# A change to a kernel

A Trainium2 kernel in Tile for eight cores. Each change is traced through the code before it is run; then its result is given, and at the end why.

## The inputs

From the reference program:

~~~python
kernel_name = 'mk_xattn_seq_d1_seqx_r4_dbc7b7'
~~~

The reference program's inputs, by name, type and shape, before any split over the cores:

~~~text
x: bfloat16 [16, 128, 320]
ctx_2048: bfloat16 [16, 128, 512]
L0_xattn_to_q_w: bfloat16 [320, 320]
L0_xattn_to_k_w: bfloat16 [512, 320]
L0_xattn_to_v_w: bfloat16 [512, 320]
L0_xattn_to_k_object_w: bfloat16 [512, 320]
L0_xattn_to_v_object_w: bfloat16 [512, 320]
L0_xattn_to_k_others_w: bfloat16 [512, 320]
L0_xattn_to_v_others_w: bfloat16 [512, 320]
L0_xattn_to_k_ip_w: bfloat16 [512, 320]
L0_xattn_to_v_ip_w: bfloat16 [512, 320]
L0_xattn_to_out_w: bfloat16 [320, 320]
L0_xattn_to_out_b: bfloat16 [320]
~~~

## The kernel

This version passes the check below.

~~~python
import concourse.bass as bass
from concourse import mybir
from concourse.libnrt import (
    PhysicalAddress,
    get_dma_mask_from_physical,
    logical_to_physical_core_id,
)
BF = mybir.dt.bfloat16
F32 = mybir.dt.float32
I32 = mybir.dt.int32
U32 = mybir.dt.uint32
AF = mybir.ActivationFunctionType
ALU = mybir.AluOpType
AX = mybir.AxisListType
ET = mybir.EngineType
ALL = [list(range(8))]
MESH = ("core_a", "core_b", "hbm")
SAFE = -1.0
LO = [0, 77, 120, 124, 128]
SMALL = ["L0_xattn_to_k_object_w", "L0_xattn_to_k_others_w",
         "L0_xattn_to_v_object_w", "L0_xattn_to_v_others_w"]
def _tiles():
    out = []
    for g in (0, 1):
        out.append([[(j, 2 * g + ii, e, 8 * j + 2 * (2 * g + ii) + e, 4 * j + 2 * ii + e)
                     for j in (0, 1) for e in (0, 1)] for ii in (0, 1)])
    out.append([[(2, 2 + ii, e, 16 + 2 * ii + e, 2 * ii + e) for e in (0, 1)] for ii in (0, 1)])
    return out
TILES = _tiles()
def input_shard_spec():
    spec = {"x": (MESH, None, None)}
    for n in SMALL:
        spec[n] = (None, MESH)
    return spec
def kernel(tc, ins, outs):
    nc = tc.nc
    out = outs[0]
    x, ctx = ins["x"], ins["ctx_2048"]
    W = {k: ins["L0_xattn_" + k] for k in
         ("to_q_w", "to_k_w", "to_v_w", "to_k_ip_w", "to_v_ip_w", "to_out_w", "to_out_b")}
    with tc.manual_schedule(), \
            tc.tile_pool(name="c", bufs=1) as cp, tc.tile_pool(name="w", bufs=4) as wp, \
            tc.tile_pool(name="zs", bufs=4, space=bass.MemoryType.PSUM) as zs, \
            tc.tile_pool(name="zo", bufs=2, space=bass.MemoryType.PSUM) as zo, \
            tc.tile_pool(name="zm", bufs=2, space=bass.MemoryType.PSUM) as zm:
        T = lambda name, shape, dt=BF: cp.tile([128] + shape, dt, name=name)
        S = lambda shape, dt=F32: zs.tile([128] + shape, dt, tag="s", name="s")
        O = lambda shape, dt=F32: zo.tile([128] + shape, dt, tag="o", name="o")
        M = lambda shape, dt=F32: zm.tile([128] + shape, dt, tag="m", name="m")
        ctxs = T("ctxs", [512])
        nc.scalar.dma_start(out=ctxs[:], in_=ctx[:, 77:85, :])
        wsm = T("wsm", [4, 4, 40])
        for m, n in enumerate(SMALL):
            [nc.sync, nc.scalar][m % 2].dma_start(out=wsm[:, m], in_=ins[n].rearrange("(p j) d -> p j d", j=4))
        pid = nc.sync.partition_id()
        ct = T("ct", [2, 512])
        nc.sync.dma_start(out=ct[:], in_=ctx[bass.ds(pid * 2, 2), :, :].rearrange("b t c -> t b c"))
        xs = T("xs", [2, 320])
        nc.scalar.dma_start(out=xs[:], in_=x.rearrange("b t c -> t b c"))
        wq = cp.tile([80, 4, 320], BF, name="wq")
        nc.scalar.dma_start(out=wq[:], in_=W["to_q_w"].rearrange("(p j) d -> p j d", j=4))
        wkt, wki, wvt, wvi = [T(n, [4, 320]) for n in ("to_k_w", "to_k_ip_w", "to_v_w", "to_v_ip_w")]
        def loadw(t, name):
            nc.sync.dma_start(out=t[:], in_=W[name].rearrange("(p j) d -> p j d", j=4))
        loadw(wkt, "to_k_w")
        loadw(wki, "to_k_ip_w")
        warm = T("warm", [1], F32)
        nc.gpsimd.memset(warm[:], 0.0)
        pmf = T("pmf", [128], I32)
        nc.gpsimd.iota(pmf[:], [[-1, 128]], base=0, channel_multiplier=1)
        nc.scalar.activation(warm[:], warm[:], AF.Exp)
        wz = T("wz", [512])
        nc.vector.memset(wz[:].bitcast(U32), 0)
        wps = M([512])
        def spin(n, cols=512):
            for _ in range(n):
                nc.tensor.matmul(wps[:, 0:cols], wz[:, 0:128], wz[:, 0:cols], start=True, stop=True)
        kvs = T("kvs", [2, 2, 320])
        nc.vector.memset(kvs[:].rearrange("p a b c -> p (a b c)").bitcast(U32), 0)
        ident = T("ident", [128])
        nc.vector.tensor_scalar(ident[:], pmf[:], 0, None, op0=ALU.is_equal)
        pidx = pmf[:, 0:1]
        pb = T("pb", [2], I32)
        nc.vector.tensor_scalar(pb[:, 0:1], pidx, 4, None, op0=ALU.bitwise_and)
        nc.vector.tensor_scalar(pb[:, 1:2], pidx, 16, None, op0=ALU.bitwise_and)
        msk = T("msk", [4], F32)
        nc.vector.tensor_scalar(msk[:, 0:1], pb[:, 0:1], 0, None, op0=ALU.is_equal)
        nc.vector.tensor_scalar(msk[:, 1:2], pb[:, 0:1], 4, None, op0=ALU.is_equal)
        nc.vector.tensor_scalar(msk[:, 2:3], pb[:, 1:2], 0, None, op0=ALU.is_equal)
        nc.vector.tensor_scalar(msk[:, 3:4], pb[:, 1:2], 16, None, op0=ALU.is_equal)
        cti = T("cti", [4, 2, 128])
        nc.vector.memset(cti[:].rearrange("p a b c -> p (a b c)").bitcast(U32), 0)
        vb = T("vb", [2, 20, 4, 16])
        nc.vector.memset(vb[:].rearrange("p a b c d -> p (a b c d)").bitcast(U32), 0)
        on = T("on", [2, 3, 4, 128])
        nc.gpsimd.memset(on[:, :, 2, :, 64:128], 0.0)
        ot = T("ot", [2, 3, 128])
        nc.gpsimd.memset(ot[64:128, :, 2], 1.0)
        gat = T("gat", [8, 2, 320])
        ctsT = T("ctsT", [4, 128])
        ctT = T("ctT", [4, 2, 77])
        xt = cp.tile([80, 4, 2, 128], BF, name="xt")
        fidx = T("fidx", [128], I32)
        nc.gpsimd.iota(fidx[:], [[1, 128]], base=0, channel_multiplier=0)
        ones = T("ones", [128])
        nc.gpsimd.memset(ones[:], 1.0)
        si = T("si", [6], I32)
        nc.gpsimd.iota(si[:], [[-4, 6]], base=128, channel_multiplier=1)
        negT = T("negT", [2, 128])
        nc.gpsimd.memset(negT[:], 0.0)
        spin(5)
        tp = O([4, 128], BF)
        for j in range(4):
            nc.tensor.transpose(tp[:, j], ctxs[:, j::4], ident[:])
        nc.vector.tensor_copy(ctsT[:], tp[:])
        ge = T("ge", [5], F32)
        for s, lo in enumerate(LO):
            nc.vector.tensor_scalar(ge[:, s:s + 1], pidx, lo, None, op0=ALU.is_ge)
        seg = T("seg", [4], F32)
        nc.vector.tensor_tensor(seg[:], ge[:, 0:4], ge[:, 1:5], op=ALU.subtract)
        segb = T("segb", [4])
        nc.vector.tensor_copy(segb[:], seg[:])
        hp = T("hp", [129], I32)
        nc.vector.tensor_scalar(hp[:, 0:128], fidx[:], 4, None, op0=ALU.logical_shift_right)
        nc.vector.tensor_scalar(hp[:, 128:129], pidx, 4, None, op0=ALU.logical_shift_right)
        hpf = T("hpf", [1], F32)
        nc.vector.tensor_copy(hpf[:], hp[:, 128:129])
        blk = T("blk", [128])
        nc.vector.tensor_scalar(blk[:], hp[:, 0:128], hpf[:], None, op0=ALU.is_equal)
        spin(2)
        sp = O([4, 40])
        for j in range(4):
            nc.tensor.matmul(sp[:], ctsT[:, j], wsm[:, :, j], start=j == 0, stop=j == 3)
        stmp = T("stmp", [2, 40], F32)
        ssb = T("ssb", [2, 40])
        nc.vector.tensor_scalar(stmp[:], sp[:, 0::2], msk[:, 0:1], None, op0=ALU.mult)
        nc.vector.scalar_tensor_tensor(ssb[:], sp[:, 1::2], msk[:, 1:2], stmp[:],
                                       op0=ALU.mult, op1=ALU.add)
        with tc.collective(replica_groups=ALL, shared_outs=[kvs[:]], sems=1) as cc:
            tot = 0
            for w in (0, 1):
                tot += cc.remote_dma_broadcast_einops(
                    kvs[120:128, w].rearrange("q b (R d) -> q b R d", R=8), ssb[:, w],
                    remote_sem=cc.sems[0], rearrange="R (S b q) d -> S q b R d",
                    sizes={"b": 2, "q": 8})
            cc.wait_inc(cc.sems[0], tot, acquire=[kvs[:]])
        nc.vector.tensor_copy(wvt[:, 0, 0:1], ssb[:, 0, 0:1])
        loadw(wvt, "to_v_w")
        loadw(wvi, "to_v_ip_w")
        wo = T("wo", [3, 320])
        for j in (0, 1):
            nc.sync.dma_start(out=wo[64 * j:64 * j + 64, 0:2],
                              in_=W["to_out_w"][128 * j:128 * j + 128].rearrange("(g r) c -> r g c", g=2))
        nc.sync.dma_start(out=wo[0:64, 2], in_=W["to_out_w"][256:320])
        nc.sync.dma_start(out=wo[64:65, 2], in_=W["to_out_b"][:].unsqueeze(0))
        for b in (0, 1):
            xp = S([4, 128], BF)
            for j in range(4):
                nc.tensor.transpose(xp[0:80, j], xs[:, b, j::4], ident[:])
            nc.scalar.copy(xt[:, :, b], xp[0:80])
        spin(1)
        for b in (0, 1):
            tp = S([4, 128], BF)
            for j in range(4):
                nc.tensor.transpose(tp[:, j], ct[:, b, j::4], ident[:])
            nc.vector.tensor_copy(ctT[:, :, b], tp[:, :, 0:77])
            nc.scalar.copy(cti[:, :, b, 77:120], tp[:, :, 85:128])
        qT = T("qT", [3, 2, 128])
        amax = T("amax", [6], F32)
        kT = T("kT", [3, 2, 128])
        ke = [[T("ke%d%d" % (j, e), [2, 128]) for e in (0, 1)] for j in range(3)]
        for j in range(3):
            lo = min(128 * j, 192)
            qp = [O, O, M][j]([2, 128])
            for c in range(4):
                nc.tensor.matmul(qp[:], wq[:, c, lo:lo + 128], xt[:, c], start=c == 0, stop=c == 3)
            nc.scalar.copy(qT[:, j], qp[:])
            nc.vector.tensor_reduce(amax[:, j:j + 1], qT[:, j], axis=AX.XY, op=ALU.max, apply_absolute_value=True)
        sm = T("sm", [6], I32)
        nc.vector.tensor_scalar(sm[:], si[:], 31, None, op0=ALU.bitwise_and)
        ind = T("ind", [6, 128])
        for s in range(4):
            nc.vector.tensor_scalar(ind[:, :, LO[s]:LO[s + 1]],
                                    sm[:].unsqueeze(2).broadcast_to([128, 6, LO[s + 1] - LO[s]]),
                                    s, None, op0=ALU.is_equal)
        kps = [S([2, 128]) for j in range(3)]
        for w, rhs, lo_, hi_ in ((wkt, ctT[:], 0, 77), (wki, cti[:, :, :, 77:120], 77, 120)):
            for j in range(3):
                lo = min(128 * j, 192)
                for c in range(4):
                    nc.tensor.matmul(kps[j][:, :, lo_:hi_], w[:, c, lo:lo + 128], rhs[:, c],
                                     start=c == 0, stop=c == 3)
        for j in range(3):
            lo = min(128 * j, 192)
            for b in (0, 1):
                nc.tensor.matmul(kps[j][:, b, 120:128], kvs[:, 0, b, lo:lo + 128], ident[:, 120:128],
                                 start=True, stop=True)
            nc.scalar.copy(kT[:, j], kps[j][:])
            if j < 2:
                for e in (0, 1):
                    nc.vector.tensor_scalar(ke[j][e][:], kT[:, j], msk[:, 2 + e:3 + e], None, op0=ALU.mult)
        def vproj(s, b, ring, evac):
            m = 77 if s == 0 else 128
            vp = ring([20, 16])
            for c in range(4):
                nc.tensor.matmul(vp[0:m], [ctT, cti][s][:, c, b, 0:m], [wvt, wvi][s][:, c],
                                 start=c == 0, stop=c == 3)
            evac(vb[0:m, b, :, s], vp[0:m])
        steps = [(b, g) for b in (0, 1) for g in range(3)]
        pt, st = {}, {}
        osb = T("osb", [2, 320])
        def scores(n, shift):
            b, g = steps[n]
            st[n] = [S([4, 128]) for ii in (0, 1)]
            for k in range(len(TILES[g][0])):
                for ii in (0, 1):
                    j, i, e, h, slot = TILES[g][ii][k]
                    r = slice(32 * i, 32 * i + 32)
                    nc.tensor.matmul(st[n][ii][:, k], ke[j][e][r, b], qT[r, j, b], start=True, stop=not shift)
                    if shift:
                        nc.tensor.matmul(st[n][ii][:, k], ind[r, 2 * j + e], negT[r, b], start=False, stop=True)
        def expo(n):
            m = len(TILES[steps[n][1]][0])
            if n not in pt:
                pt[n] = wp.tile([128, 2, 4, 128], BF, tag="pt", name="pt")
            for ii in (0, 1):
                nc.scalar.activation(pt[n][:, ii, 0:m], st[n][ii][:, 0:m], AF.Exp, scale=0.25)
        def maxima(b):
            negm = T("negm%d" % b, [4, 8, 4])
            nc.vector.memset(negm[:], 0.0)
            for banks in TILES:
                for heads in banks:
                    sq = S([4, 128])
                    for k, (j, i, e, h, slot) in enumerate(heads):
                        r = slice(32 * i, 32 * i + 32)
                        nc.tensor.matmul(sq[:, k], qT[r, j, b], ke[j][e][r, b], start=True, stop=True)
                    n, i, t = len(heads), heads[0][1], 2 * heads[0][0]
                    for s in range(4):
                        nc.vector.tensor_reduce(negm[:, i, t:t + n, s], sq[:, 0:n, LO[s]:LO[s + 1]],
                                                axis=AX.X, op=ALU.max, negate=True)
            tp = M([128], BF)
            nc.tensor.transpose(tp[:], negm[:].rearrange("p i s t -> p (i s t)"), ident[:])
            nc.vector.tensor_copy(negT[:, b], tp[:])
        def pv(n):
            b, g = steps[n]
            m = 2 * len(TILES[g][0])
            lt = M([8, 4])
            heads = [(ii, k) + TILES[g][ii][k][3:] for ii in (0, 1) for k in range(m // 2)]
            for ii, k, h, slot in heads:
                nc.tensor.matmul(lt[:, slot], pt[n][:, ii, k], segb[:], start=True, stop=True)
            rl = wp.tile([128, 8, 4], F32, tag="rl", name="rl")
            nc.vector.reciprocal(rl[:, 0:m], lt[:, 0:m])
            o = O([8, 4, 16])
            for ii, k, h, slot in heads:
                nc.tensor.matmul(o[:, slot], pt[n][:, ii, k], vb[:, b, h], start=True, stop=True)
            nc.vector.tensor_tensor(
                on[:, b, g, :, 0:16 * m].rearrange("p s (h d) -> p h s d", d=16), o[:, 0:m],
                rl[:, 0:m].unsqueeze(3).broadcast_to([128, m, 4, 16]), op=ALU.mult)
        def comb(n):
            b, g = steps[n]
            op = M([128])
            for s in range(4):
                nc.tensor.matmul(op[:], on[:, b, g, s], ident[:], start=s == 0, stop=s == 3)
            m = 128 if g < 2 else 64
            nc.scalar.copy(ot[0:m, b, g], op[0:m])
        fp = {}
        def proj(b, g):
            if g < 0:
                fp[b] = [S([160]) for c in (0, 1)]
            for c in (0, 1):
                cs = slice(160 * c, 160 * c + 160)
                if g < 0:
                    nc.tensor.matmul(fp[b][c][:], ident[:], xs[:, b, cs], start=True, stop=False)
                    continue
                m = 128 if g < 2 else 65
                nc.tensor.matmul(fp[b][c][:], ot[0:m, b, g], wo[0:m, g, cs], start=False, stop=g == 2)
                if g == 2:
                    [nc.vector.tensor_copy, nc.scalar.copy][c](osb[:, b, cs], fp[b][c][:])
        for b in (0, 1):
            for s in (2, 3):
                nc.gpsimd.tensor_scalar(vb[96:128, b, :, s],
                                        kvs[96:128, 1, b].rearrange("p (h d) -> p h d", d=16),
                                        seg[96:128, s:s + 1], None, op0=ALU.mult)
        vproj(0, 0, O, nc.scalar.copy)
        scores(0, False)
        expo(0)
        nc.vector.tensor_reduce(amax[:, 3:6], kT[:].rearrange("p j b k -> p j (b k)"), axis=AX.X, op=ALU.max,
                                apply_absolute_value=True)
        aprod = T("aprod", [3])
        nc.vector.tensor_tensor(aprod[:], amax[:, 0:3], amax[:, 3:6], op=ALU.mult)
        for e in (0, 1):
            nc.vector.tensor_scalar(ke[2][e][:], kT[:, 2], msk[:, 2 + e:3 + e], None, op0=ALU.mult)
        scores(1, False)
        expo(1)
        vproj(1, 0, O, nc.vector.tensor_copy)
        bnd = M([8])
        nc.tensor.matmul(bnd[:, 0:3], blk[:], aprod[:], start=True, stop=True)
        ok = T("ok", [3])
        nc.vector.tensor_scalar(ok[:], bnd[:, 0:3], 4.0 * SAFE, None, op0=ALU.is_le)
        vproj(0, 1, M, nc.vector.tensor_copy)
        cnt = M([1])
        for j in range(3):
            nc.tensor.matmul(cnt[:], ones[:], ok[:, j:j + 1], start=j == 0, stop=j == 2)
        cnti = T("cnti", [1], I32)
        nc.vector.tensor_copy(cnti[:], cnt[:])
        scores(2, False)
        expo(2)
        pv(0)
        safe = nc.values_load(cnti[0:1, 0:1], engines=(ET.PE, ET.Activation, ET.DVE), min_val=0, max_val=384)
        with tc.If(safe < 384, preferred_fallthrough_block=False):
            for b in (0, 1):
                maxima(b)
            for n in range(3):
                scores(n, True)
                expo(n)
            pv(0)
        scores(3, True)
        expo(3)
        pv(1)
        scores(4, True)
        vproj(1, 1, M, nc.vector.tensor_copy)
        comb(0)
        expo(4)
        pv(2)
        scores(5, True)
        comb(1)
        expo(5)
        pv(3)
        comb(2)
        pv(4)
        for g in range(-1, 3):
            proj(0, g)
        comb(3)
        pv(5)
        proj(1, -1)
        proj(1, 0)
        comb(4)
        proj(1, 1)
        comb(5)
        proj(1, 2)
        with tc.collective(replica_groups=ALL, shared_outs=[gat[:]], sems=4) as cc:
            for arm in tc.SwitchCoreId([ET.Pool], n=128):
                rank = arm.logical % 8
                phys = lambda r: logical_to_physical_core_id(arm.logical - rank + r, arm.node_id_4)
                dst = phys(0)
                pa_ = PhysicalAddress.from_phys(dst, node_id=arm.node_id_4)
                for b in (0, 1):
                    if rank:
                        cc.remote_dma(gat[:, rank, b], osb[:, b], remote_sem=cc.sems[2 * b + rank // 4],
                                      dma_engine_mask=get_dma_mask_from_physical(phys(rank), dst),
                                      pid=pa_.pnc, routing_id=pa_.rid)
                if rank == 0:
                    cc.wait_entry_barrier(synchronizes=[gat[:]])
                    for b in (0, 1):
                        for f, ranks in enumerate((range(1, 4), range(4, 8))):
                            n = sum(bin(get_dma_mask_from_physical(phys(r), dst)).count("1") for r in ranks)
                            cc.wait_inc(cc.sems[2 * b + f], n, acquire=[gat[:, ranks[0]:ranks[-1] + 1, b]])
        ov = out[:, :, :].rearrange("(r b) t c -> b t r c", b=2)
        with tc.If(pid == 0):
            for b in (0, 1):
                nc.sync.dma_start(out=ov[b][:, 0], in_=osb[:, b])
                for lo, hi in ((1, 4), (4, 8)):
                    nc.sync.dma_start(out=ov[b][:, lo:hi], in_=gat[:, lo:hi, b])
~~~

## The check

Each version is built for the chip and then run in the instruction-level simulator with its race detector on. The run must end, and the outputs must be finite and agree with the reference within bounds. A version can fail by a data race, a semaphore race, a deadlock, NaN or inf, wrong values, a read of memory that it has not written, or a refusal by the build. The simulator fills memory that was never written with NaN and refuses most reads of bytes that still belong to an earlier tile. Tile gives a tile its slot at its first write; tiles of one tag take their slots in the order in which the code first writes them, while other ready work may be reordered; a deadlock over slots is found when the kernel is built.

## Change 1, to the kernel above

~~~diff
--- before.py
+++ after.py
@@ -199,13 +199,18 @@
             if j < 2:
                 for e in (0, 1):
                     nc.vector.tensor_scalar(ke[j][e][:], kT[:, j], msk[:, 2 + e:3 + e], None, op0=ALU.mult)
+        vp = {}
         def vproj(s, b, ring, evac):
             m = 77 if s == 0 else 128
-            vp = ring([20, 16])
+            vp[s, b] = ring([20, 16])
             for c in range(4):
-                nc.tensor.matmul(vp[0:m], [ctT, cti][s][:, c, b, 0:m], [wvt, wvi][s][:, c],
+                nc.tensor.matmul(vp[s, b][0:m], [ctT, cti][s][:, c, b, 0:m], [wvt, wvi][s][:, c],
                                  start=c == 0, stop=c == 3)
-            evac(vb[0:m, b, :, s], vp[0:m])
+            if evac is not None:
+                vevac(s, b, evac)
+        def vevac(s, b, evac):
+            m = 77 if s == 0 else 128
+            evac(vb[0:m, b, :, s], vp[s, b][0:m])
         steps = [(b, g) for b in (0, 1) for g in range(3)]
         pt, st = {}, {}
         osb = T("osb", [2, 320])
@@ -288,32 +293,33 @@
                                 apply_absolute_value=True)
         aprod = T("aprod", [3])
         nc.vector.tensor_tensor(aprod[:], amax[:, 0:3], amax[:, 3:6], op=ALU.mult)
-        for e in (0, 1):
-            nc.vector.tensor_scalar(ke[2][e][:], kT[:, 2], msk[:, 2 + e:3 + e], None, op0=ALU.mult)
         scores(1, False)
         expo(1)
-        vproj(1, 0, O, nc.vector.tensor_copy)
         bnd = M([8])
         nc.tensor.matmul(bnd[:, 0:3], blk[:], aprod[:], start=True, stop=True)
         ok = T("ok", [3])
         nc.vector.tensor_scalar(ok[:], bnd[:, 0:3], 4.0 * SAFE, None, op0=ALU.is_le)
-        vproj(0, 1, M, nc.vector.tensor_copy)
+        vproj(1, 0, O, None)
         cnt = M([1])
         for j in range(3):
             nc.tensor.matmul(cnt[:], ones[:], ok[:, j:j + 1], start=j == 0, stop=j == 2)
         cnti = T("cnti", [1], I32)
         nc.vector.tensor_copy(cnti[:], cnt[:])
-        scores(2, False)
-        expo(2)
-        pv(0)
+        for e in (0, 1):
+            nc.vector.tensor_scalar(ke[2][e][:], kT[:, 2], msk[:, 2 + e:3 + e], None, op0=ALU.mult)
+        vproj(0, 1, M, None)
         safe = nc.values_load(cnti[0:1, 0:1], engines=(ET.PE, ET.Activation, ET.DVE), min_val=0, max_val=384)
         with tc.If(safe < 384, preferred_fallthrough_block=False):
             for b in (0, 1):
                 maxima(b)
-            for n in range(3):
+            for n in (0, 1):
                 scores(n, True)
                 expo(n)
-            pv(0)
+        vevac(1, 0, nc.vector.tensor_copy)
+        scores(2, True)
+        expo(2)
+        pv(0)
+        vevac(0, 1, nc.vector.tensor_copy)
         scores(3, True)
         expo(3)
         pv(1)
~~~

### Trace

1. The hunks in order.
 - Hunk 1: `vproj` keeps its PSUM tile in a dict `vp[s, b]`, and its evacuation moves to `vevac(s, b, evac)`. It touches `vb` and one bank of tag "o" or "m".
 - Hunk 2a: the two `ke[2][e]` masks move from before `scores(1, False)` to after `cnti`.
 - Hunk 2b: `vproj(1, 0, O, None)` moves to after `ok`, and `vproj(0, 1, M, None)` to after the masks. Both are left unevacuated, and tag "m" order changes.
 - Hunk 2c: unshifted `scores(2)`, `expo(2)` and the early `pv(0)` are removed.
 - Hunk 2d: the `If` body runs n = 0, 1 only, without `pv(0)`.
 - Hunk 2e: after the `If` come `vevac(1,0)`, `scores(2, True)`, `expo(2)`, `pv(0)` and `vevac(0,1)`.

2. Names in hunk 1. `vp = {}` is bound before `vproj`, and both functions only index it. `vevac` is defined before the first call `vproj(0, 0, O, nc.scalar.copy)`. Keys used are (0,0), (1,0), (0,1), (1,1), each created once by `vp[s, b] = ring([20, 16])`. The later `vevac(1, 0, ...)` and `vevac(0, 1, ...)` find keys already set. In `vevac`, m is 128 for s = 1 and 77 for s = 0, matching the rows written. A tile is 20·16·4 = 1280 bytes, inside a 2 KiB bank. The deferred copies are VectorE reads of PSUM into bf16 SBUF, which is legal.

3. Does anything read `ke[2]` before its new place? Step n = 0 is (b 0, g 0) and n = 1 is (b 0, g 1). `TILES[0]` and `TILES[1]` hold j in (0, 1) only, so `scores(0)` and `scores(1)` read `ke[0]` and `ke[1]`. Those are written in the `if j < 2` loop. First readers of `ke[2]` are `maxima(0)` and `maxima(1)`, in their third `banks` entry with j = 2, and then `scores(2, True)`. All come after `nc.vector.tensor_scalar(ke[2][e][:], ...)`, which sits before `values_load`. `aprod` reads `amax`, not `ke`. Order holds, and the cross-engine dependency is on a named tile.

4. Who fills `vb` before each `pv`? `pv(0)` has b = 0 and reads `vb[:, 0, h]` over all four s.
 - s = 0: rows 0–76 come from `vproj(0,0)` with immediate evacuation; the rest is the zero memset.
 - s = 1: `vevac(1, 0, nc.vector.tensor_copy)`, traced right after the `If` and before `pv(0)`.
 - s = 2, 3: the gpsimd writes, unchanged.

 `pv(1)` and `pv(2)` are also b = 0. `pv(3)` is the first with b = 1. It needs `vevac(0,1)`, which stands after `pv(0)`, and `vproj(1,1)`, which stands after `scores(4, True)`; both precede `pv(3)`. No slice is read early.

5. Both branch outcomes. `SAFE = -1.0` gives `ok = (bnd <= -4)`. `bnd` sums products of absolute maxima, so `ok` is 0, `cnt` is 0, and `safe < 384` is always taken. `scores(0)` and `scores(1)` are redone with the shift, and `expo` rewrites `pt[0]` and `pt[1]`. `pt[2]` is now made once, after the `If`, from shifted scores. The old `If` body also ended with shifted scores for n = 2. Were the branch skipped, `negT` would be its zero memset and the added product would be 0, so both paths stay well defined. `ind` and `negT` were written earlier. `pv(0)` now runs once, after the final `pt[0]`. Numbers are the same as before.

6. PSUM accumulation in `scores(2, True)`. Each column block does a `start=True` matmul and then at once `start=False` into the same columns; the next block's start clears bits only after that pair is done. The two `ii` banks are separate tiles, so row tiles i = 2 and i = 3 never share one. In the deferred `vproj`, four matmuls c = 0..3 form one group in a bank of its own, and later `start=True` matmuls go to other live tiles' banks. The Trainium skill's PSUM page says a `first_mm` clears bits and not data, and only in its own bank, so the sums waiting in `vp[1,0]` and `vp[0,1]` survive.

7. Tag "m", two slots: can it deadlock, since `vp[0,1]` is live across the `If`? First-write order is wps, qp for j = 2, bnd, cnt, vp[0,1], tp(b 0), tp(b 1), lt(0), lt(1). wps ends at the last `spin`, and qp at its copy and reduce. bnd ends at `ok`, so vp[0,1] can take its slot. cnt ends at the `cnti` copy, so tp(0) can take that one. tp(0) ends at `nc.vector.tensor_copy(negT[:, b], tp[:])`, and tp(1) needs one free slot. Allocation is from a free pool, so tp(1) takes tp(0)'s slot, and lt(0) takes tp(1)'s. lt(0) ends at the reciprocal, and then `vevac(0,1)` frees the other slot. Each wait has its release earlier in program order. Under strict rotation tp(1) would want the slot of vp[0,1], whose release lies after the `If`; that would be a cycle. The free-pool allocation closes it, and this is the tightest point of the change.

8. Tag "o", two slots: vp[0,0], vp[1,0], o(0), o(1). vp[0,0] is freed by the scalar copy. vp[1,0] lives across the `If`, whose body no longer makes any "o" tile. `vevac(1,0)` precedes o(0). Even under rotation this closes.

9. Tag "s", four slots. st(0) and st(1) fill four and are freed by `expo(0)` and `expo(1)`. In the `If`, twelve `sq` tiles pass through, each released by its own reduces, followed by two pairs of st. After it come st(2) and st(3). Each release precedes the next need.

10. Tag "pt", four slots: pt0, pt1, pt2, pt3, then pt4. pt4 needs pt0 back, and `pv(0)` and `pv(1)` are both traced before `expo(4)`. Tag "rl" has one fewer user.

11. Ordering across the branch. vp[1,0] is written by TensorE before it and read by VectorE after it; ScalarE rewrites `pt` inside it and TensorE reads `pt` after it. These are ordinary tile accesses with generated semaphores. The passing `If` already had such crossings (`negT`, `pt`). How waits are emitted around an arm lies in the builder and is not printed.

12. Weighing. No unwritten read, value change or bank overlap turned up. The riskiest new access is `vevac(0, 1, nc.vector.tensor_copy)`, which holds an "m" bank through both `maxima` calls and `lt` of `pv(0)`. The line that closes it is the `negT` copy that releases each `tp`. If that fails, the failure would be a slot deadlock at build. The forecast is a pass.

Verdict before the run: it passes the check (chance of passing: 82 in 100).

### Result

The version deadlocked.

~~~text
concourse.bass_interp.DeadlockException: Deadlock detected!
Tile m_456 (needed by I-403, BassTileConditionalBlock from kernel.py::312) is waiting for a slot of tag 'm' (without tag= or offset=, a tile's tag is its name) of pool 'zm' (bufs=2); only 1 of that tag's slots is held (by m_386), but this control-flow block can't start until as many are free as its body uses.
If the tiles on a line above must be live at the same time, raise bufs= for their tag or give some of them another tag.
Core 0, ins I-554, InstTensorCopy from kernel.py::213 deadlocked waiting for instruction I-403, BassTileConditionalBlock from kernel.py::312 to start in instruction I-554
Core 0, ins I-557, InstMatmult from kernel.py::224 deadlocked waiting for instruction I-403, BassTileConditionalBlock from kernel.py::312 to start in instruction I-557
Core 0, ins I-557, InstMatmult from kernel.py::224 deadlocked waiting for instruction I-538, InstMatmult from kernel.py::224 to start in instruction I-557
Core 0, ins I-558, InstMatmult from kernel.py::226 deadlocked waiting for instruction I-458, InstTensorCopy from kernel.py::248 to complete in instruction I-558
Core 0, ins I-558, InstMatmult from kernel.py::226 deadlocked waiting for instruction I-557, InstMatmult from kernel.py::224 to start in instruction I-558
Core 0, ins I-558, InstMatmult from kernel.py::226 deadlocked waiting for instruction I-538, InstMatmult from kernel.py::224 to start in instruction I-558
Core 0, ins I-559, InstMatmult from kernel.py::224 deadlocked waiting for instruction I-558, InstMatmult from kernel.py::226 to start in instruction I-559
Core 0, ins I-559, InstMatmult from kernel.py::224 deadlocked waiting for instruction I-557, InstMatmult from kernel.py::224 to start in instruction I-559
Core 0, ins I-560, InstMatmult from kernel.py::226 deadlocked waiting for instruction I-458, InstTensorCopy from kernel.py::248 to complete in instruction I-560
[cut]
~~~

## Trying a fix

The message says that the `If` block cannot start: its tile m_456 waits for a slot of tag "m", which has two, and one is held by m_386. The tag "m" tile live across the `If` is `vp[0, 1]`, written by `vproj(0, 1, M, None)`. Its only reader is now `vevac(0, 1, ...)`, after the block. The body calls `maxima` twice, each with one `tp = M([128], BF)`, so its demand is two slots, wanted free at the start. Step 7 let the second `tp` reuse the first's slot inside the body. Leaving `vproj(0, 1, M, None)` unevacuated set this off. This repair keeps both "m" slots free at the entry while deferring the copy. The body makes no "o" tile, so ring `O` can hold both deferred projections. The message is cut at its end.

~~~diff
--- before.py
+++ after.py
@@ -308,5 +308,5 @@
         for e in (0, 1):
             nc.vector.tensor_scalar(ke[2][e][:], kT[:, 2], msk[:, 2 + e:3 + e], None, op0=ALU.mult)
-        vproj(0, 1, M, None)
+        vproj(0, 1, O, None)
         safe = nc.values_load(cnti[0:1, 0:1], engines=(ET.PE, ET.Activation, ET.DVE), min_val=0, max_val=384)
         with tc.If(safe < 384, preferred_fallthrough_block=False):
~~~

At the entry `bnd` and `cnt` are read out, so both "m" slots are free. Tag "o" is now full there: `vp[0, 1]` takes the slot that the copy of `vp[0, 0]` frees, beside `vp[1, 0]`. After the block `vevac(1, 0, ...)` frees a slot for the `o` of `pv(0)`, and `vevac(0, 1, ...)` frees the other. No bank is added. The remaining risk is a stricter block rule for tag "s", whose four slots `expo(0)` and `expo(1)` release. Chance of passing: 88 in 100.

The patched version passed the check.

The run confirms that with `vp[0, 1]` in tag "o" the build gets past the `If` and the outputs pass; the patched version was not run on a chip. The patch cures the fault for the check. Both copies stay deferred past the block. What it gives up is a free "o" slot across the `If`, where the body makes no "o" tile.

## Why change 1 failed

The deciding rule comes from the message: for a tag such as "m" here, whose tiles in the body are all made there, a conditional block starts only when as many slots of the tag are free as its body uses. With one "m" slot free and the block refused, that need must be two. Before the change, `vproj(0, 1, M, nc.vector.tensor_copy)` read its tile out ahead of the branch, so no "m" slot was held there.

On a chip. The build stops while the instructions are being ordered, so no program exists and nothing reaches a chip.

The trace in hindsight. Step 7 reached the right place and closed it wrongly. It let "tp(1) takes tp(0)'s slot" inside the `If`, then wrote "The free-pool allocation closes it". That assumed it is enough for slots to be handed out tile by tile within the arm. `tc.If` makes its body one discrete unit, so the count to make was two `tp` tiles against the one slot that `vp[0, 1]` left free.

Its line "Each wait has its release earlier in program order" is false for the block's own wait. Step 12 named the access the riskiest and a slot deadlock as its failure, but forecast a pass; its claim that the `negT` copy closes the point is false, since that copy is inside the block that cannot start. A smaller slip in step 7 is that `qp` ends at its copy alone, because the reduce reads `qT`.

Step 9 reasons tile by tile in the same way. Its conclusion holds: `expo(0)` and `expo(1)` free all four "s" slots before the `If`, and the patched version passed with twelve `sq` tiles and four score tiles in the body. Step 8 holds too, since the body makes no "o" tile. Step 11 looked at data crossing the branch, not at slots the block needs at entry.

To carry over. When a change keeps a pool tile live across a Tile `If`, with its last reader after the block, compare the slots of its tag left free at entry with what the body uses of that tag (here two `tp` tiles, bufs=2). A body may make more tiles than the tag has slots, as the sixteen "s" tiles in four slots show, but do not count on reuse inside the body to make do with fewer slots at entry.
